# A change to a kernel

A Trainium2 kernel in Tile for eight cores. Each change is traced through the code before it is run; then its result is given, and at the end why.

## The reference

~~~python
import numpy as np
import jax
import jax.numpy as jnp
def _softmax(x, axis=-1):
    return jax.nn.softmax(x, axis=axis)
def _gelu(x):
    return jax.nn.gelu(x, approximate=True)
def _silu(x):
    return jax.nn.silu(x)
def _sigmoid(x):
    return jax.nn.sigmoid(x)
def _layernorm(x, axis=-1, eps=1e-05):
    m = jnp.mean(x, axis=axis, keepdims=True)
    v = jnp.var(x, axis=axis, keepdims=True)
    return (x - m) / jnp.sqrt(v + eps)
def _scatter_add(tgt, idx, src, axis=0):
    return tgt.at[idx].add(src)
def _segment_sum(src, seg, n):
    return jax.ops.segment_sum(src, seg, n)
kernel_name = 'mk_conv_preact_d1_conv_nhwc512_r2_c3d0ce'
def setup_float32(seed: int=0):
    np.random.seed(seed)
    _w = jnp.asarray
    def _rec_inputs():
        import jax
        import jax.numpy as jnp
        _gk = jax.random.key(0)
        x = -0.0003957 + 1 * jax.random.normal(jax.random.fold_in(_gk, 1), (8, 56, 56, 256), jnp.float32)
        return x
    x = _rec_inputs()
    def _L0_conv_setup():
        import jax, jax.numpy as jnp
        import numpy as np
        DIM = 256
        HEADS = 8
        HEAD_DIM = DIM // HEADS
        N_WIN = 7
        TOPK = 4
        SCALE = DIM ** (-0.5)
        def _grid2seq(t, rs):
            B, C, H, W = t.shape
            rh, rw = (H // rs[0], W // rs[1])
            t = t.reshape(B, HEADS, HEAD_DIM, rh, rs[0], rw, rs[1])
            t = t.transpose(0, 1, 3, 5, 4, 6, 2)
            return (t.reshape(B, HEADS, rh * rw, rs[0] * rs[1], HEAD_DIM), rh, rw)
        def _seq2grid(t, rh, rw, rs):
            B, m, nreg, _, d = t.shape
            t = t.reshape(B, m, rh, rw, rs[0], rs[1], d)
            t = t.transpose(0, 1, 6, 2, 4, 3, 5)
            return t.reshape(B, m * d, rh * rs[0], rw * rs[1])
        key = jax.random.key(0)
        ks = jax.random.split(key, 7)
        B, H, W = (8, 56, 56)
        x = jax.random.normal(ks[0], (B, H, W, DIM), dtype=jnp.float32)
        qkv_w = jax.random.normal(ks[1], (3 * DIM, DIM), dtype=jnp.float32) * DIM ** (-0.5)
        qkv_b = jnp.zeros((3 * DIM,), dtype=jnp.float32)
        lepe_w = jax.random.normal(ks[2], (DIM, 1, 3, 3), dtype=jnp.float32) * 0.1
        lepe_b = jnp.zeros((DIM,), dtype=jnp.float32)
        out_w = jax.random.normal(ks[3], (DIM, DIM), dtype=jnp.float32) * DIM ** (-0.5)
        out_b = jnp.zeros((DIM,), dtype=jnp.float32)
        return {'x': x, 'qkv_w': qkv_w, 'qkv_b': qkv_b, 'lepe_w': lepe_w, 'lepe_b': lepe_b, 'out_w': out_w, 'out_b': out_b}
    _L0_conv_all = _L0_conv_setup()
    _L0_conv_in = {k: v for k, v in _L0_conv_all.items() if k in ('qkv_w', 'qkv_b', 'lepe_w', 'lepe_b', 'out_w', 'out_b')}
    del _L0_conv_all
    return {'x': x, 'L0_conv_qkv_w': _L0_conv_in['qkv_w'], 'L0_conv_qkv_b': _L0_conv_in['qkv_b'], 'L0_conv_lepe_w': _L0_conv_in['lepe_w'], 'L0_conv_lepe_b': _L0_conv_in['lepe_b'], 'L0_conv_out_w': _L0_conv_in['out_w'], 'L0_conv_out_b': _L0_conv_in['out_b']}
def reference_float32(x, L0_conv_qkv_w, L0_conv_qkv_b, L0_conv_lepe_w, L0_conv_lepe_b, L0_conv_out_w, L0_conv_out_b):
    import jax
    import jax.numpy as jnp
    def _L0_conv_ref(x, qkv_w, qkv_b, lepe_w, lepe_b, out_w, out_b):
        import jax, jax.numpy as jnp
        import numpy as np
        DIM = 256
        HEADS = 8
        HEAD_DIM = DIM // HEADS
        N_WIN = 7
        TOPK = 4
        SCALE = DIM ** (-0.5)
        def _grid2seq(t, rs):
            B, C, H, W = t.shape
            rh, rw = (H // rs[0], W // rs[1])
            t = t.reshape(B, HEADS, HEAD_DIM, rh, rs[0], rw, rs[1])
            t = t.transpose(0, 1, 3, 5, 4, 6, 2)
            return (t.reshape(B, HEADS, rh * rw, rs[0] * rs[1], HEAD_DIM), rh, rw)
        def _seq2grid(t, rh, rw, rs):
            B, m, nreg, _, d = t.shape
            t = t.reshape(B, m, rh, rw, rs[0], rs[1], d)
            t = t.transpose(0, 1, 6, 2, 4, 3, 5)
            return t.reshape(B, m * d, rh * rs[0], rw * rs[1])
        xc = x.transpose(0, 3, 1, 2)
        N, C, H, W = xc.shape
        rs = (H // N_WIN, W // N_WIN)
        qkv = jnp.einsum('nchw,oc->nohw', xc, qkv_w) + qkv_b[None, :, None, None]
        q, k, v = jnp.split(qkv, 3, axis=1)
        def pool(t):
            t = t.reshape(N, C, N_WIN, rs[0], N_WIN, rs[1])
            return t.mean(axis=(3, 5))
        q_r = jax.lax.stop_gradient(pool(q)).transpose(0, 2, 3, 1).reshape(N, N_WIN * N_WIN, C)
        k_r = jax.lax.stop_gradient(pool(k)).reshape(N, C, N_WIN * N_WIN)
        a_r = q_r @ k_r
        _, idx_r = jax.lax.top_k(a_r, TOPK)
        idx_r = jnp.broadcast_to(idx_r[:, None], (N, HEADS, N_WIN * N_WIN, TOPK))
        qs, rh, rw = _grid2seq(q, rs)
        ks_, _, _ = _grid2seq(k, rs)
        vs, _, _ = _grid2seq(v, rs)
        bsz, nh, kv_nreg, kv_rsz, hd = ks_.shape
        q_nreg = qs.shape[2]
        idx = idx_r[:, :, :, :, None, None]
        key_g = jnp.take_along_axis(ks_[:, :, None], idx, axis=3)
        val_g = jnp.take_along_axis(vs[:, :, None], idx, axis=3)
        key_g = key_g.reshape(bsz, nh, q_nreg, TOPK * kv_rsz, hd)
        val_g = val_g.reshape(bsz, nh, q_nreg, TOPK * kv_rsz, hd)
        attn = jnp.einsum('bhnqd,bhnkd->bhnqk', qs * SCALE, key_g)
        attn = jax.nn.softmax(attn, axis=-1)
        out = jnp.einsum('bhnqk,bhnkd->bhnqd', attn, val_g)
        out = _seq2grid(out, rh, rw, rs)
        lepe = jax.lax.conv_general_dilated(v, lepe_w, window_strides=(1, 1), padding='SAME', feature_group_count=DIM, dimension_numbers=('NCHW', 'OIHW', 'NCHW'))
        lepe = lepe + lepe_b[None, :, None, None]
        out = out + lepe
        out = jnp.einsum('nchw,oc->nohw', out, out_w) + out_b[None, :, None, None]
        return out.transpose(0, 2, 3, 1)
    def _gn(v, G=32, eps=1e-05):
        B_, H_, W_, C_ = v.shape
        g = v.reshape(B_, H_, W_, G, C_ // G)
        m = jnp.mean(g, axis=(1, 2, 4), keepdims=True)
        s = jnp.var(g, axis=(1, 2, 4), keepdims=True)
        return ((g - m) / jnp.sqrt(s + eps)).reshape(v.shape)
    def _ln_c(v, eps=1e-06):
        m = jnp.mean(v, axis=-1, keepdims=True)
        s = jnp.var(v, axis=-1, keepdims=True)
        return (v - m) / jnp.sqrt(s + eps)
    def _ln_t(v, eps=1e-05):
        m = jnp.mean(v, axis=-1, keepdims=True)
        s = jnp.var(v, axis=-1, keepdims=True)
        return (v - m) / jnp.sqrt(s + eps)
    def _to_tokens(v):
        B_, H_, W_, C_ = v.shape
        return v.reshape(B_, H_ * W_, C_)
    def _from_tokens(t, like):
        return t.reshape(like.shape)
    x = x + _L0_conv_ref(_gn(x), L0_conv_qkv_w, L0_conv_qkv_b, L0_conv_lepe_w, L0_conv_lepe_b, L0_conv_out_w, L0_conv_out_b)
    return x
_drawn_inputs = setup_float32
def setup_float32(seed=0):
    import zlib
    import numpy as np
    out = dict(_drawn_inputs(seed))
    spreads = {'L0_conv_qkv_b': (0.0, 0.1), 'L0_conv_lepe_b': (0.0, 0.1), 'L0_conv_out_b': (0.0, 0.1)}
    factors = {}
    for name, (base, spread) in spreads.items():
        noise = np.random.default_rng([zlib.crc32(name.encode()), seed]).standard_normal(out[name].shape)
        drawn = base * np.exp(spread * noise) if base else spread * noise
        out[name] = jnp.asarray(drawn.astype(out[name].dtype))
    for name, factor in factors.items():
        out[name] = (out[name] * factor).astype(out[name].dtype)
    return out
def setup_inputs():
    return {k: jnp.asarray(v).astype(jnp.bfloat16) for k, v in setup_float32(0).items()}
def reference(**inputs):
    out = reference_float32(**{k: v.astype(jnp.float32) for k, v in inputs.items()})
    return jax.tree.map(lambda v: v.astype(jnp.bfloat16), out)
~~~

## The kernel

This version passes the check below.

~~~python
from contextlib import ExitStack
import numpy as np
import ml_dtypes
import concourse.bass as bass
from concourse import mybir
from concourse.libnrt import PhysicalAddress, logical_to_physical_core_id, get_dma_mask_from_physical
bf = mybir.dt.bfloat16
f32 = mybir.dt.float32
i32 = mybir.dt.int32
u32 = mybir.dt.uint32
ET = mybir.EngineType
AF = mybir.ActivationFunctionType
ALU = mybir.AluOpType
AX = mybir.AxisListType
REC = 388
def input_shard_spec():
    return {"x": (("core_a", "core_b", "hbm"), None, None, None)}
def kernel(tc, ins, outs):
    nc = tc.nc
    PE, V, A, G, SP = nc.tensor, nc.vector, nc.scalar, nc.gpsimd, nc.sync
    x = ins["x"]
    qkv_w, qkv_b = ins["L0_conv_qkv_w"], ins["L0_conv_qkv_b"]
    lepe_w, lepe_b = ins["L0_conv_lepe_w"], ins["L0_conv_lepe_b"]
    out_w, out_b = ins["L0_conv_out_w"], ins["L0_conv_out_b"]
    out = outs[0]
    outf = out[:, :, :, :].rearrange("b h w c -> b (h w) c")
    cb = np.zeros((128, 128 + 8 + 128 + 32), np.float32)
    for c in range(96):
        cb[c, 264 + c % 32] = 1.0
    cb[:, :128] = np.eye(128)
    for p in range(112):
        cb[p, 128 + (p % 14) // 2] = 1.0 / 64
    cb[:, 136:264] = 1.0
    cf = np.zeros((128, 258), np.float32)
    for p in range(128):
        cf[p, (p // 8) * 8:(p // 8) * 8 + 8] = 1.0 / 8
    cf[:, 128:256] = np.eye(128)
    for p in range(128):
        cf[p, 256 + (p // 32) % 2] = 1.0
    cb_d = nc.inline_tensor(cb.astype(ml_dtypes.bfloat16), name="cb_const")
    cf_d = nc.inline_tensor(cf, name="cf_const")
    with tc.sbuf_pool(name="sb", bufs=1) as p, tc.tile_pool(name="dr", bufs=1, space=bass.MemoryType.DRAM) as dp, ExitStack() as es:
        pro = es.enter_context(ExitStack())
        pp0 = pro.enter_context(tc.psum_pool(name="ps0", bufs=1))
        banks = [pp0.tile([128, 512], f32, name=f"B{i}")[:] for i in range(8)]
        S, O, M = [], [], []
        VD = dp.tile([2, 128, 3364], bf, name="VD")
        cbt = p.tile([128, 296], bf, name="cbt")
        cft = p.tile([128, 258], f32, name="cft")
        x_sb = [p.tile([112, 4, 256], bf, name=f"x{s}") for s in range(7)]
        w_sb = p.tile([128, 6, 256], bf, name="w_sb")
        wo_sb = p.tile([128, 2, 256], bf, name="wo_sb")
        brow = p.tile([1, 1280], bf, name="brow")
        lwx = p.tile([96, 8, 3], bf, name="lwx")
        R = [dp.tile([8, 448, 256], bf, name=f"R{s}") for s in range(7)]
        xf = x[:, :, :, :].rearrange("b h w c -> (b h w) c")
        A.dma_start(out=cbt[:], in_=cb_d[:, :])
        for s in range(7):
            SP.dma_start(out=x_sb[s][:], in_=xf[448 * s:448 * s + 448, :].rearrange("(p t) c -> p t c", t=4))
        A.dma_start(out=brow[0:1, 1024:1280], in_=out_b[:].unsqueeze(0))
        A.dma_start(out=w_sb[:], in_=qkv_w[:, :].rearrange("(k p) c -> p k c", p=128))
        A.dma_start(out=cft[:], in_=cf_d[:, :])
        A.dma_start(out=wo_sb[:], in_=out_w[:, :].rearrange("(k p) c -> p k c", p=128))
        SP.dma_start(out=brow[0:1, 0:256], in_=qkv_b[0:256].unsqueeze(0))
        for e in range(2):
            SP.dma_start(out=brow[0:1, 512 + 128 * e:640 + 128 * e].rearrange("o (k d) -> o k d", d=32),
                         in_=qkv_b[512:768].unsqueeze(0).rearrange("o (k e d) -> o e k d", k=4, e=2)[:, e])
            SP.dma_start(out=brow[0:1, 768 + 128 * e:896 + 128 * e].rearrange("o (k d) -> o k d", d=32),
                         in_=lepe_b[:].unsqueeze(0).rearrange("o (k e d) -> o e k d", k=4, e=2)[:, e])
        lwn = p.tile([32, 8, 9], bf, name="lwn")
        SP.dma_start(out=lwn[:], in_=lepe_w[:, :, :, :].rearrange("(k c) o a b -> c k (o a b)", c=32))
        I = cbt[:, 0:128]
        ones = cbt[:, 136:264]
        A.preload_act_table_set("natural_log_exp_and_others")
        with tc.collective(replica_groups=[list(range(8))], shared_outs=[r[:] for r in R], sems=7) as cc, tc.manual_schedule():
            mm = PE.matmul
            xT = [p.tile([128, 2, 448], bf, name=f"xT{s}") for s in range(7)]
            KV = p.tile([128, 49, REC], bf, name="KV")
            VTp = p.tile([128, 2, 58, 58], bf, name="VTp")
            for r in (0, 57):
                G.memset(VTp[:, :, r, :], 0.0)
                G.memset(VTp[:, :, 1:57, r], 0.0)
            XL = [p.tile([96, 2, 4, 580], bf, name=f"XL{i}") for i in range(2)]
            KVo = KV[:, :, 256:388].rearrange("p r (k e) -> p r k e", e=33)
            for k in range(4):
                G.memset(KVo[:, :, k, 32], 1.0)
            WT = p.tile([128, 2, 768], bf, name="WT")
            WTf = p.tile([128, 2, 512], f32, name="WTf")
            WoT = p.tile([128, 2, 256], bf, name="WoT")
            WTs = p.tile([128, 2, 768], bf, name="WTs")
            ob_b = p.tile([128, 256], f32, name="ob_b")
            xb = [p.tile([112, 4, 256], f32, name=f"xb{s}") for s in range(7)]
            wz = p.tile([128, 512], bf, name="wz")
            V.memset(wz[:], 0.0)
            def warm(n, b=6):
                for _ in range(n):
                    mm(banks[b][:, 0:512], wz[:, 0:128], wz[:], start=True, stop=True)
            def wt_part(h):
                bk = [banks[6], banks[7]]
                for k in range(6):
                    b = bk[0][:, k * 128:k * 128 + 128] if k < 4 else bk[1][:, (k - 4) * 128 + 256:(k - 4) * 128 + 384]
                    mm(b, w_sb[:, k, h * 128:h * 128 + 128], I, start=True, stop=True)
                V.tensor_copy(WT[:, h, 0:512], bk[0][:, 0:512])
                A.copy(WT[:, h, 512:768].rearrange("p (e k d) -> p e k d", e=2, k=4),
                       bk[1][:, 256:512].rearrange("p (k e d) -> p e k d", k=4, e=2))
                G.tensor_copy(WTf[:, h, :], WT[:, h, 0:512])
            epst = p.tile([128, 1], f32, name="epst")
            G.memset(epst[:], 1e-5)
            warm(9)
            mm(banks[7][:, 0:256], ones[0:1, :], brow[0:1, 1024:1280], start=True, stop=True)
            A.copy(ob_b[:], banks[7][:, 0:256])
            pooled = p.tile([128, 2, 49], f32, name="pooled")
            pbank = banks[7]
            for s in range(7):
                for h in range(2):
                    tb = banks[(2 * s + h) % 4]
                    tv = tb[:, 0:448].rearrange("p (r i k t) -> p t i r k", r=7, i=8, k=2, t=4)
                    for t in range(4):
                        lh = x_sb[s][:, t, h * 128:h * 128 + 128]
                        mm(tv[:, t], lh, I[0:112, 0:112], start=True, stop=True)
                        mm(pbank[:, h * 49 + s * 7:h * 49 + s * 7 + 7], lh, cbt[0:112, 128:135],
                           start=(t == 0), stop=(t == 3))
                        mm(banks[4 + h][:, 0:128], lh, lh, start=(s == 0 and t == 0), stop=(s == 6 and t == 3))
                    if h == 0:
                        A.copy(xT[s][:, h, :], tb[:, 0:448])
                    else:
                        V.tensor_copy(xT[s][:, h, :], tb[:, 0:448])
                G.tensor_tensor(xb[s][:], x_sb[s][:], ob_b[0:112, :].unsqueeze(1).to_broadcast([112, 4, 256]), ALU.add)
                if s in (3, 4):
                    wt_part(s - 3)
            wop = p.tile([128, 2, 2, 128], bf, name="wop")
            for k in range(2):
                for e in range(2):
                    G.tensor_copy(wop[:, k, e].rearrange("p (b d) -> p b d", d=32),
                                  wo_sb[:, k, :].rearrange("p (b e d) -> p e b d", b=4, e=2)[:, e])
            st = p.tile([128, 2, 2], f32, name="st")
            V.tensor_copy(pooled[:], pbank[:, 0:98].rearrange("p (h r) -> p h r", h=2))
            V.reduce_sum(st[:, 0, :], pooled[:], axis=AX.X)
            dg = p.tile([128, 128], f32, name="dgscr")
            for h in range(2):
                V.scalar_tensor_tensor(dg[:], banks[4 + h][:, 0:128], 1.0, cft[:, 128:256], ALU.mult, ALU.mult,
                                       accum_out=st[:, 1, h:h + 1])
            b0, b1 = banks[6], banks[7]
            bq_ap = [brow[0:1, 0:128], brow[0:1, 128:256]]
            bv_ap = [brow[0:1, 512 + 128 * e:640 + 128 * e] for e in range(2)]
            bl_ap = [brow[0:1, 768 + 128 * e:896 + 128 * e] for e in range(2)]
            for i in range(6):
                mm(b0[:, 300 + i:301 + i], (bq_ap + bv_ap + bl_ap)[i], ones[0:1, 0:1], start=True, stop=True)
            warm(2, 0)
            mm(b0[:, 0:4], cft[:, 0:128], st[:].rearrange("p a h -> p (a h)"), start=True, stop=True)
            warm(6, 0)
            mean = p.tile([128, 2], f32, name="mean")
            msq = p.tile([128, 2], f32, name="msq")
            var = p.tile([128, 2], f32, name="var")
            rstd = p.tile([128, 2], f32, name="rstd")
            V.tensor_scalar(mean[:], b0[:, 0:2], 1.0 / 49, None, ALU.mult)
            V.tensor_tensor(msq[:], mean[:], mean[:], ALU.mult)
            V.scalar_tensor_tensor(var[:], b0[:, 2:4], 1.0 / 3136, msq[:], ALU.mult, ALU.subtract)
            V.tensor_scalar(var[:], var[:], 0.0, None, ALU.max)
            A.activation(rstd[:], var[:], AF.Ln, bias=epst[:])
            A.activation(rstd[:], rstd[:], AF.Exp, scale=-0.5)
            y = p.tile([128, 2, 49], f32, name="y")
            for h in range(2):
                V.tensor_scalar(WTs[:, h, 256:512], WT[:, h, 256:512], rstd[:, h:h + 1], None, ALU.mult)
            for h in range(2):
                V.tensor_scalar(y[:, h, :], pooled[:, h, :], mean[:, h:h + 1], rstd[:, h:h + 1], ALU.subtract, ALU.mult)
            bcol = p.tile([128, 6], f32, name="bcol")
            V.tensor_copy(bcol[:], b0[:, 300:306])
            for lo, hi in ((512, 768), (0, 256)):
                for h in range(2):
                    V.tensor_scalar(WTs[:, h, lo:hi], WT[:, h, lo:hi], rstd[:, h:h + 1], None, ALU.mult)
            mhl = p.tile([128, 2, 2], bf, name="mhl")
            V.tensor_copy(mhl[:, :, 0], mean[:])
            V.tensor_tensor(mhl[:, :, 1], mean[:], mhl[:, :, 0], ALU.subtract)
            WTs_v = WTs[:, :, 512:768].rearrange("p h (e c) -> p h e c", e=2)
            load = {"A": 0.0, "V": 0.0}
            def on_act(cols):
                ca, cv = (61 + cols) / 1.2, (65 + cols) / 0.96
                if load["A"] + ca <= load["V"] + cv:
                    load["A"] += ca
                    return True
                load["V"] += cv
                return False
            nb = [0]
            def bank():
                b = banks[nb[0] % 6]
                nb[0] += 1
                return b
            def kproj(s):
                for f in range(2):
                    b = bank()
                    for h in range(2):
                        mm(b[:, 0:448], WTs[:, h, 256 + f * 128:384 + f * 128], xT[s][:, h, :], start=(h == 0), stop=(h == 1))
                    for e in range(2):
                        o = KV[:, s * 7:s * 7 + 7, f * 128 + e * 64:f * 128 + e * 64 + 64]
                        i = b[:, 0:448].rearrange("p (r q) -> p r q", q=64)
                        if on_act(448):
                            A.activation(o, i, AF.Copy, scale=cft[:, 256 + e:257 + e])
                        else:
                            V.tensor_scalar(o, i, cft[:, 256 + e:257 + e], None, ALU.mult)
            def vproj(r0):
                n = min(4, 49 - r0)
                b = bank()
                for r in range(r0, r0 + n):
                    s, j = divmod(r, 7)
                    for h in range(2):
                        for e in range(2):
                            mm(b[64 * e:64 * e + 64, (r - r0) * 128:(r - r0) * 128 + 128],
                               xT[s][:, h, j * 64:j * 64 + 64], WTs_v[:, h, e], start=(h == 0), stop=(h == 1))
                o = KVo[:, r0:r0 + n, :, 0:32]
                i = b[:, 0:n * 128].rearrange("p (r k d) -> p r k d", k=4, d=32)
                if on_act(n * 128):
                    A.copy(o, i)
                else:
                    V.tensor_copy(o, i)
            qr = p.tile([128, 2, 49], f32, name="qr")
            kr_ = p.tile([128, 2, 49], f32, name="kr_")
            kproj(0)
            for f in range(2):
                for half, c0 in ((0, 0), (1, 256)):
                    for h in range(2):
                        mm(b1[:, (half * 2 + f) * 49:(half * 2 + f) * 49 + 49],
                           WTf[:, h, c0 + f * 128:c0 + f * 128 + 128], y[:, h, :], start=(h == 0), stop=(h == 1))
            for f in range(2):
                V.tensor_scalar(qr[:, f, :], b1[:, f * 49:f * 49 + 49], bcol[:, f:f + 1], None, ALU.add)
            V.tensor_copy(kr_[:], b1[:, 98:196].rearrange("p (f r) -> p f r", f=2))
            load["V"] += 900
            kproj(1)
            for f in range(2):
                mm(b1[0:49, 256:305], qr[:, f, :], kr_[:, f, :], start=(f == 0), stop=(f == 1))
            ar = p.tile([49, 49], f32, name="ar")
            mx = p.tile([49, 8], f32, name="mx")
            mi = p.tile([49, 8], u32, name="mi")
            mib = p.tile([49, 4], bf, name="mib")
            iexp = p.tile([49, 49, 4], bf, name="iexp")
            ix = p.tile([1, 196], i32, name="ix")
            V.tensor_copy(ar[:], b1[0:49, 256:305])
            V.max(out=mx[:], in_=ar[:])
            V.max_index(mi[:], mx[:], ar[:])
            V.tensor_copy(mib[:], mi[:, 0:4])
            V.tensor_tensor(iexp[:], I[0:49, 0:49].unsqueeze(2).to_broadcast([49, 49, 4]),
                            mib[:].unsqueeze(1).to_broadcast([49, 49, 4]), ALU.mult)
            load["V"] += 1400
            for i in range(4):
                for h in range(2):
                    lh = WTs[:, h, i * 128:i * 128 + 128] if i < 2 else WTs_v[:, h, i - 2]
                    mm(b0[:, 320 + 2 * i:322 + 2 * i], lh, mhl[:, h, :], start=(h == 0), stop=(h == 1))
            beff = p.tile([128, 4], f32, name="beff")
            bL = p.tile([128, 2], f32, name="bL")
            bt = p.tile([128, 4], f32, name="bt")
            V.reduce_sum(bt[:], b0[:, 320:328].rearrange("p (i c) -> p i c", c=2), axis=AX.X)
            V.tensor_tensor(beff[:], bcol[:, 0:4], bt[:], ALU.subtract)
            V.tensor_tensor(bL[:], beff[:, 2:4], bcol[:, 4:6], ALU.add)
            kproj(2)
            kproj(3)
            mm(b1[0:1, 308:504], ones[0:49, 0:1], iexp[:].rearrange("p r k -> p (r k)"), start=True, stop=True)
            V.tensor_scalar(ix[:], b1[0:1, 308:504], float(REC // 2), None, ALU.mult)
            for s in range(4, 7):
                kproj(s)
            for r0 in range(0, 49, 4):
                vproj(r0)
            dgl = p.tile([96, 24, 32], bf, name="dgl")
            for dx in range(3):
                V.tensor_copy(lwx[32 * dx:32 * dx + 32], lwn[:].rearrange("p k (a b) -> p b k a", b=3)[:, dx])
            def late_consts():
                V.tensor_tensor(dgl[:], cbt[0:96, 264:296].unsqueeze(1).to_broadcast([96, 24, 32]),
                                lwx[:].rearrange("p k a -> p (k a)").unsqueeze(2).to_broadcast([96, 24, 32]), ALU.mult)
                bo = mbank()
                for e in range(2):
                    for k in range(2):
                        mm(bo[:, e * 256 + k * 128:e * 256 + k * 128 + 128], wop[:, k, e], I, start=True, stop=True)
                V.tensor_copy(WoT[:], bo[:, 0:512].rearrange("p (e o) -> p e o", e=2))
            NST, NPT = 4, 3
            stg = [p.tile([128, 4, REC], bf, name=f"stg{i}") for i in range(NST)]
            PT = [p.tile([128, 1024], bf, name=f"PT{i}") for i in range(NPT)]
            Q = [p.tile([128, 2, 448], bf, name=f"Q{i}") for i in range(2)]
            On = [p.tile([128, 4, 2, 128], bf, name=f"On{i}") for i in range(2)]
            OL = [p.tile([128, 2, 448], bf, name=f"OL{i}") for i in range(2)]
            rc = [p.tile([128, 7, 8], f32, name=f"rc{i}") for i in range(7)]
            ost = [p.tile([112, 4, 256], bf, name=f"ost{s}") for s in range(4)]
            KV32 = KV[:].rearrange("p r c -> p (r c)").bitcast(f32)
            regs = {}
            def gather(n):
                s, j = divmod(n, 7)
                if j == 0:
                    _, vals = nc.values_load_multi_w_load_instructions(
                        ix[0:1, s * 28:s * 28 + 28], engines=[ET.Pool], min_val=0, max_val=48 * (REC // 2),
                        skip_runtime_bounds_check_because="indices come from max_index over 49 columns")
                    regs[s] = vals
                for k in range(4):
                    v = regs[s][j * 4 + k]
                    G.tensor_copy(stg[n % NST][:, k, :].bitcast(f32), KV32[:, bass.ds(v, REC // 2)])
            def scores(n):
                s, j = divmod(n, 7)
                t, st_ = S[n % 2], stg[n % NST]
                for k in range(4):
                    for f in range(2):
                        for b in range(2):
                            mm(t[:, b, f * 256 + k * 64:f * 256 + k * 64 + 64],
                               st_[64 * b:64 * b + 64, k, f * 128:f * 128 + 128],
                               Q[s % 2][64 * b:64 * b + 64, f, j * 64:j * 64 + 64], start=True, stop=True,
                               tile_position=(64 * b, 0))
            def expo(n):
                A.activation(PT[n % NPT][:].rearrange("p (k b q) -> p b k q", b=2, q=64),
                             S[n % 2][:].rearrange("p b (k q) -> p b k q", q=64), AF.Exp, scale=0.0625)
            def av(n):
                s, j = divmod(n, 7)
                for f in range(2):
                    for k in range(4):
                        for e in range(2):
                            mm(O[0][:, e, f * 66:f * 66 + 66],
                               PT[n % NPT][64 * e:64 * e + 64, (f * 4 + k) * 128:(f * 4 + k) * 128 + 128],
                               stg[n % NST][64 * e:64 * e + 64, k, 256 + f * 66:322 + f * 66],
                               start=(k == 0), stop=(k == 3), tile_position=(64 * e, 0))
                q, rp = divmod(j, 2)
                Ov = O[0][:, :, 0:132].rearrange("p e (f b d) -> p e f b d", f=2, b=2)
                V.reciprocal(rc[s][:, j, :].rearrange("p (e k) -> p e k", e=2), O[0][:, :, 0:132].rearrange("p e (k d) -> p e k d", d=33)[:, :, :, 32])
                r_ = rc[s][:, j, :].rearrange("p (e f b) -> p e f b", e=2, f=2)
                for b in range(2):
                    P_ = slice(64 * b, 64 * b + 64)
                    V.tensor_tensor(On[s % 2][64 * rp:64 * rp + 64, q].rearrange("p e (f b d) -> p e f b d", f=2, b=2)[:, :, :, b],
                                    Ov[P_, :, :, b, 0:32], r_[P_, :, :, b].unsqueeze(3).to_broadcast([64, 2, 2, 32]), ALU.mult)
            mi_ = [0]
            def mbank():
                if not M:
                    return bank()
                mi_[0] += 1
                return M[mi_[0] % 2]
            def qproj(s, f, fin=None):
                b = mbank()
                for h in range(2):
                    mm(b[:, 0:448], WTs[:, h, f * 128:f * 128 + 128], xT[s][:, h, :], start=(h == 0), stop=(h == 1))
                V.tensor_scalar(Q[s % 2][:, f, :], b[:, 0:448], beff[:, f:f + 1], None, ALU.add)
            def vdump(s):
                a, b = (0 if s == 0 else 464 * s + 58), (3364 if s == 6 else 464 * s + 522)
                SP.dma_start(out=VD[:, :, a:b].rearrange("e c x -> c e x"),
                             in_=VTp[:].rearrange("p e r w -> p e (r w)")[:, :, a:b])
            def vt(s, e):
                b = mbank()
                for h in range(2):
                    mm(b[:, 0:448], WTs_v[:, h, e], xT[s][:, h, :].rearrange("p (r i j) -> p i r j", r=7, i=8),
                       start=(h == 0), stop=(h == 1))
                V.tensor_scalar(VTp[:, e, 1 + 8 * s:9 + 8 * s, 1:57], b[:, 0:448].rearrange("p (i w) -> p i w", i=8),
                                beff[:, 2 + e:3 + e], None, ALU.add)
                if e == 1:
                    vdump(s)
            Lb = {}
            def shift(s):
                for dx in range(3):
                    SP.dma_start(out=XL[s % 2][32 * dx:32 * dx + 32, :, :, 0:578].rearrange("p e g x -> p (e g) x"),
                                 in_=VD[:, :, 464 * s + dx:464 * s + dx + 578].rearrange("e (g c) x -> c (e g) x", c=32))
            def lepe(s, e):
                Lb[s, e] = mbank()
                for a in range(3):
                    for g in range(4):
                        mm(Lb[s, e][32 * g:32 * g + 32, 0:448].rearrange("p (i w) -> p i w", i=8),
                           dgl[:, (2 * g + e) * 3 + a, :],
                           XL[s % 2][:, e, g, :].rearrange("p (r w) -> p r w", w=58)[:, a:a + 8, 0:56],
                           start=(a == 0), stop=(a == 2), tile_position=(0, 32 * g))
            def ot(s, e):
                L = Lb[s, e]
                for q in range(4):
                    if q < 3:
                        o = L[:, 0:448].rearrange("p (i r j) -> p r i j", i=8, r=7)[:, 2 * q:2 * q + 2]
                        mm(o, On[s % 2][:, q, e, :], I, start=False, stop=True, skip_group_check=True)
                    else:
                        o = L[:, 0:448].rearrange("p (i r j) -> p r i j", i=8, r=7)[:, 6]
                        mm(o, On[s % 2][0:64, q, e, :], I[0:64, 0:64], start=False, stop=True, skip_group_check=True)
                V.tensor_scalar(OL[s % 2][:, e, :], L[:, 0:448], bL[:, e:e + 1], None, ALU.add)
            def proj(s, tp):
                b = mbank()
                for t in range(2):
                    for e in range(2):
                        mm(b[0:112, t * 256:t * 256 + 256], OL[s % 2][:, e, :].rearrange("p (w t) -> p t w", t=4)[:, 2 * tp + t],
                           WoT[:, e, :], start=(e == 0), stop=(e == 1))
                V.tensor_tensor(ost[s % 4][:, 2 * tp:2 * tp + 2, :], b[0:112, 0:512].rearrange("p (t c) -> p t c", t=2),
                                xb[s][:, 2 * tp:2 * tp + 2, :], ALU.add)
            def send(s):
                for arm in tc.SwitchCoreId([ET.Pool, ET.SP], n=128):
                    rank = arm.logical % 8
                    base = arm.logical - rank
                    dst = logical_to_physical_core_id(base, arm.node_id_4, trn_type="TRN2")
                    mask = get_dma_mask_from_physical(arm.pa.phys, dst)
                    pa = PhysicalAddress.from_phys(dst, node_id=arm.node_id_4)
                    if rank != 0:
                        cc.remote_dma(R[s][rank].rearrange("(p t) c -> p t c", t=4), ost[s % 4][:], remote_sem=cc.sems[s],
                                      pid=pa.pnc, routing_id=pa.rid, dma_engine_mask=mask)
                    else:
                        if s == 0:
                            cc.wait_entry_barrier(synchronizes=[r[:] for r in R])
                        n = 0
                        for r in range(1, 8):
                            ph = logical_to_physical_core_id(base + r, arm.node_id_4, trn_type="TRN2")
                            n += bin(get_dma_mask_from_physical(ph, dst)).count("1")
                        cc.wait_inc(cc.sems[s], n, acquire=[R[s][:]])
                        SP.dma_start(out=outf[1:8, 448 * s:448 * s + 448, :].rearrange("r (p t) c -> p r (t c)", p=16),
                                     in_=R[s][1:8].rearrange("r (p t) c -> p r (t c)", p=16))
            def own(s):
                SP.dma_start(out=outf[0, 448 * s:448 * s + 448, :].rearrange("(p t) c -> p t c", t=4), in_=ost[s % 4][:])
            def pieces(s):
                L = []
                add = lambda c, f, *a: L.append((c, f, a))
                if s > 0:
                    for e in range(2):
                        add(750, lepe, s - 1, e)
                        add(250, ot, s - 1, e)
                    for tp in range(2):
                        add(440, proj, s - 1, tp)
                    add(0, own, s - 1)
                    add(0, send, s - 1)
                if s < 6:
                    for f in range(2):
                        add(380, qproj, s + 1, f)
                if s + 2 < 7:
                    for e in range(2):
                        add(380, vt, s + 2, e)
                if s == 6:
                    for e in range(2):
                        add(750, lepe, 6, e)
                return L
            for f in range(2):
                qproj(0, f)
            gather(0)
            gather(1)
            gather(2)
            for s in range(2):
                for e in range(2):
                    vt(s, e)
            late_consts()
            pro.close()
            pp = es.enter_context(tc.psum_pool(name="ps", bufs=1))
            S.extend(pp.tile([128, 2, 512], f32, name=f"S{i}") for i in range(2))
            O.append(pp.tile([128, 2, 512], f32, name="O"))
            M.extend(pp.tile([128, 512], f32, name=f"M{i}") for i in range(2))
            scores(0)
            for n in range(49):
                s, j = divmod(n, 7)
                if j == 0:
                    work = pieces(s)
                    shift(s)
                    tot = sum(c for c, _, _ in work)
                    done = 0.0
                expo(n)
                if n + 1 < 49 and j < 6:
                    scores(n + 1)
                if n > 0:
                    av(n - 1)
                if n + 3 < 49:
                    gather(n + 3)
                while work and (done < tot * (j + 1) / 7 - 1 or j == 6):
                    c, f, a = work.pop(0)
                    f(*a)
                    done += c
                if n + 1 < 49 and j == 6:
                    scores(n + 1)
            av(48)
            for e in range(2):
                ot(6, e)
            for tp in range(2):
                proj(6, tp)
            own(6)
            send(6)
~~~

## The check

Each version is built for the chip and then run in the instruction-level simulator with its race detector on. The run must end, and the outputs must be finite and agree with the reference within bounds. A version can fail by a data race, a semaphore race, a deadlock, NaN or inf, wrong values, a read of memory that it has not written, or a refusal by the build. The simulator fills memory that was never written with NaN and refuses most reads of bytes that still belong to an earlier tile. Tile gives a tile its slot at its first write; tiles of one tag take their slots in the order in which the code first writes them, while other ready work may be reordered; a deadlock over slots is found when the kernel is built.

## Change 1, to the kernel above

~~~diff
--- before.py
+++ after.py
@@ -344,6 +344,10 @@
                                 beff[:, 2 + e:3 + e], None, ALU.add)
                 if e == 1:
                     vdump(s)
+                    if s > 0:
+                        shift(s - 1)
+                    if s == 6:
+                        shift(6)
             Lb = {}
             def shift(s):
                 for dx in range(3):
@@ -393,8 +397,8 @@
                             ph = logical_to_physical_core_id(base + r, arm.node_id_4, trn_type="TRN2")
                             n += bin(get_dma_mask_from_physical(ph, dst)).count("1")
                         cc.wait_inc(cc.sems[s], n, acquire=[R[s][:]])
-                        SP.dma_start(out=outf[1:8, 448 * s:448 * s + 448, :].rearrange("r (p t) c -> p r (t c)", p=16),
-                                     in_=R[s][1:8].rearrange("r (p t) c -> p r (t c)", p=16))
+                        for r in range(1, 8):
+                            SP.dma_start(out=outf[r, 448 * s:448 * s + 448, :], in_=R[s][r])
             def own(s):
                 SP.dma_start(out=outf[0, 448 * s:448 * s + 448, :].rearrange("(p t) c -> p t c", t=4), in_=ost[s % 4][:])
             def pieces(s):
@@ -437,7 +441,6 @@
                 s, j = divmod(n, 7)
                 if j == 0:
                     work = pieces(s)
-                    shift(s)
                     tot = sum(c for c, _, _ in work)
                     done = 0.0
                 expo(n)
~~~

### Trace

1. The hunks in order.
 - Hunk 1, in `vt`: after `vdump(s)` it calls `shift(s - 1)` for s > 0, and also `shift(6)` when s == 6. It touches DRAM tile VD (read) and SBUF XL[0]/XL[1] (write) on the SP queue.
 - Hunk 2, in `send`: one SP DMA over R[s][1:8] becomes seven, one per r, into `outf[r, 448*s:...]`.
 - Hunk 3, main loop: `shift(s)` at j == 0 is removed.

2. Name and shape. `vt` calls `shift`, which is defined later in the same function. The first call of `vt` with e == 1 is in the prologue, after both `def` lines, so the closure resolves.

3. Are the VD bytes present when `shift` now reads them?
 - `shift(s)` reads columns 464s+dx to 464s+dx+578, so 464s to 464s+580 over dx 0..2. `vdump(s)` writes 464s+58 to 464s+522, with 0 as the start for s=0 and 3364 as the end for s=6.
 - First: vt(1,1) runs vdump(1), writing 522..986, then `shift(0)`, reading 0..580. vdump(0) gave 0..522, so it is covered.
 - Middle: vt(4,1) calls `shift(3)`, reading 1392..1972. vdump(2) gave 986..1450, vdump(3) 1450..1914, vdump(4) 1914..2378. Covered.
 - Last: vt(6,1) calls `shift(5)`, 2320..2900, and `shift(6)`, 2784..3364. vdump(6) ends at 3364. Covered, and in bounds.
 - Same-queue DMAs are not ordered by the queue, as the Trainium skill's DMA page states. VD is a pool tile, however, so the read after write is a tracked dependency and receives a semaphore wait.

4. Unwritten columns of XL? `lepe` reads rows a..a+7 and columns 0..55 of w=58. The largest index is 9*58+55 = 577, inside the written 0:578.

5. Is each XL buffer still free when refilled? There are two, indexed s % 2, and `lepe(s, e)` reads `XL[s % 2]`. The work order in iteration s is `lepe(s-1)`, `ot`, `proj`, `own`, `send`, `qproj(s+1)`, `vt(s+2)`.
 - Prologue: vt(1) runs shift(0), filling XL[0].
 - Iteration 0: vt(2) runs shift(1), filling XL[1].
 - Iteration 1: lepe(0) reads XL[0]; then vt(3) runs shift(2) into XL[0]. The read comes first in program order, so the refill waits for it.
 - Iteration 2: lepe(1) reads XL[1]; vt(4) runs shift(3) into XL[1].
 - Iteration 3: lepe(2) reads XL[0]; vt(5) runs shift(4) into XL[0].
 - Iteration 4: lepe(3) reads XL[1]; vt(6) runs shift(5) into XL[1], then at once `shift(6)` into XL[6 % 2] = XL[0].
 - XL[0] holds strip 4, whose reader lepe(4) is in pieces(5), i.e. iteration 5. It has not been issued when shift(6) overwrites the buffer.

6. Does anything save strip 4?
 - No other call to `shift` remains: the loop line is removed, and `vt` is called only for s = 0..6, since `if s + 2 < 7` stops at vt(6). Nothing reloads strip 4.
 - The dependency tracker follows program order. shift(6) becomes the latest writer of XL[0], and lepe(4) is ordered after it. That is an ordered access, so no race, NaN or unwritten byte arises. lepe(4) convolves rows of strip 6 instead of strip 4.
 - Iteration 6: lepe(5) reads XL[1], strip 5, correct; lepe(6) reads XL[0], strip 6, correct.

7. Size of the error. Strip 4 receives strip 6's lepe term. With weights of 0.1 over nine taps and v near unit scale, that term is about 0.3 per channel. It passes through `out_w`, whose columns have about unit norm, so the difference between two unrelated strips is about 0.4 per output element. This covers 448 of 3136 rows of every image, where x has unit scale. The check's bounds are not printed, but this is far above bf16 rounding.

8. Hunk 2. `R[s][r]` and `outf[r, 448*s:448*s+448, :]` are both [448, 256], contiguous, and row r maps to row r as before. `cc.wait_inc(cc.sems[s], n, acquire=[R[s][:]])` precedes all seven, and the destinations are disjoint. 448 divides by 16, so each can use 16 engines with few descriptors. The builder's handling of seven DMAs in one arm is not shown; nothing printed forbids it.

9. Weighing. Hunk 2 and the VD coverage close. The double `shift` at vt(6) destroys strip 4's XL[0] before its only reader on every schedule that keeps program dependencies. The forecast is finite but wrong values in image rows 32..39 of every image.

Verdict before the run: it gives wrong values (chance of passing: 4 in 100).

### Result

The version gave wrong values.

~~~text
AssertionError: relative error 1.499683e-01 > 2e-2
assert 0.1499682759234663 < 0.02
~~~

## Trying a fix

Steps 5 and 6 found it. The relative error of 1.499683e-01 against the bound 2e-2 fits step 7's difference of about 0.4 on one seventh of the rows. `shift(6)` must follow both `lepe(4, e)` calls in program order; queueing it in `pieces(5)` supplies that without another buffer.

~~~diff
--- before.py
+++ after.py
@@ -347,6 +347,4 @@
                     if s > 0:
                         shift(s - 1)
-                    if s == 6:
-                        shift(6)
             Lb = {}
             def shift(s):
@@ -409,4 +407,6 @@
                         add(750, lepe, s - 1, e)
                         add(250, ot, s - 1, e)
+                    if s == 5:
+                        add(0, shift, 6)
                     for tp in range(2):
                         add(440, proj, s - 1, tp)
~~~

In `pieces(5)` both reads of strip 4 now precede the refill of `XL[0]`, and `pieces(6)` reads strip 6 afterwards. `vdump(6)` was issued an iteration earlier, and every other early `shift` stays. No tile is added. The refill waits on SP for earlier matmuls, which need nothing behind it, so no cycle arises. The remaining doubt is the seven split output DMAs, which the failed run already carried to a numeric comparison. Chance of passing: 95 in 100.

The patched version passed the check.

The pass confirms that queueing `shift(6)` behind both `lepe(4, e)` calls cures the fault, and that the seven output DMAs agree with it in this check; the patched version was not run on a chip. It gives up loading strip 6 inside `vt` beside `vdump(6)`, while the other early loads stay. A third XL buffer indexed `s % 3` would be another place to mend; no run tried it.

## Why change 1 failed

The deciding rule comes from the code: a buffer indexed `s % 2` must not be refilled before the reader of the older strip is issued. Before the change, `shift(s)` at j == 0 kept it, because `pieces(s - 1)`, which holds `lepe(s - 2, e)`, had already been drained.

A chip would be harmed too (not run): the overwrite is in program order, so waits only enforce it.

The trace in hindsight. Steps 5 and 6 decided it, and they hold: the walk through the two XL buffers, and the count showing that no call reloads strip 4. Recounted: `shift(6)` reads 2784..3364, `vdump(6)` writes 2842..3364, and the largest XL index read is 577.

Step 7 had no printed bound to compare with; the message gives it, 2e-2.

Step 8 left the seven DMAs in one arm open ("nothing printed forbids it"). The patched version keeps them and passes, which settles that doubt for this check.

To carry over. When a change moves the loads of a two-buffer rotation earlier, list for each load the last reader of the strip it replaces and confirm that reader is issued first, above all where the final trip issues an extra load.
